# A change to a kernel

A Trainium2 kernel in raw Bass. Each change is traced through the code before it is run; then its result is given, and at the end why.

## The inputs

From the reference program:

~~~python
kernel_name = 'mk_adaln_d2_jaxref_r8_ca90e5'
~~~

The reference program's inputs, by name, type and shape:

~~~text
L0_attn_hidden_states: float32 [8, 256, 128]
L0_attn_Wq: float32 [128, 128]
L0_attn_bq: float32 [128]
L0_attn_Wv: float32 [128, 128]
L0_attn_bv: float32 [128]
L0_attn_anomaly_matrix: float32 [128, 128]
L0_ffn_router_w: float32 [128, 8]
L0_ffn_router_b: float32 [8]
L0_ffn_sw1: float32 [128, 256]
L0_ffn_sb1: float32 [256]
L0_ffn_sw2: float32 [256, 128]
L0_ffn_sb2: float32 [128]
L0_ffn_rw1: float32 [8, 128, 256]
L0_ffn_rb1: float32 [8, 256]
L0_ffn_rw2: float32 [8, 256, 128]
L0_ffn_rb2: float32 [8, 128]
L0_c: float32 [8, 128]
L0_wmod: float32 [128, 768]
L1_attn_Wq: float32 [128, 128]
L1_attn_bq: float32 [128]
L1_attn_Wk: float32 [128, 128]
L1_attn_bk: float32 [128]
L1_attn_Wv: float32 [128, 128]
L1_attn_bv: float32 [128]
L1_attn_temperature: float32 [16, 1, 1]
L1_ffn_gate_w: float32 [8, 128]
L1_ffn_w_gate: float32 [8, 128, 176]
L1_ffn_w_up: float32 [8, 128, 176]
L1_ffn_w_down: float32 [8, 176, 128]
L1_ffn_sw_gate: float32 [128, 176]
L1_ffn_sw_up: float32 [128, 176]
L1_ffn_sw_down: float32 [176, 128]
L1_ffn_shared_gate_w: float32 [1, 128]
L1_c: float32 [8, 128]
L1_wmod: float32 [128, 768]
~~~

## The kernel

This version passes the check below. Parts that the changes do not touch are left out, as marked.

~~~python
from contextlib import ExitStack
import concourse.bass as bass
from concourse import mybir
D = 128
B, S = 8, 256
TOK = B * S
NT = TOK // D
TPB = S // D
NP = B // 2
TPP = NT // NP
PT = TOK // NP
E = 8
# ... lines 13 to 17 left out
FP = C1 * D
HEADS, DH = 16, 8
HPG = 4
NG = B * HEADS // HPG
# ... lines 22 to 29 left out
def two_block_adaln(nc, a, out, scratch):
# ... lines 31 to 33 left out
    with ExitStack() as ctx:
        def sb(name, shape, dt=fp32):
            return ctx.enter_context(nc.sbuf_tensor(name, shape, dt))
        def sem(name):
            return ctx.enter_context(nc.semaphore(name))
# ... lines 39 to 45 left out
        with ExitStack() as early:
            def sb_early(name, shape, dt=fp32):
                return early.enter_context(nc.sbuf_tensor(name, shape, dt))
            PR = sb_early("PR", [128, NT, S])
            PRT = sb_early("PRT", [128, B, TPB, S])
# ... lines 51 to 54 left out
            mrow0 = sb_early("mrow0", [128, B, D])
# ... lines 56 to 66 left out
        with ExitStack() as first:
            stage0 = first.enter_context(nc.sbuf_tensor("stage0", [128, 2 * STEPS0 * D], fp32))
# ... lines 69 to 84 left out
        WH = sb("WH", [128, 3 * FP], fp32r)
        WL = sb("WL", [128, 3 * FP], fp32r)
        wmod = sb("wmod", [128, 2, 6 * D])
        act_out = wmod[:, :, :].rearrange("p l n -> p (l n)").rearrange("p (r n) -> p r n", r=3)
        cT = sb("cT", [128, 2, B]); scT = sb("scT", [128, 2, B])
        G = sb("G", [128, GR, PT])
        mrow1 = sb("mrow1", [128, B, D])
        mcol = sb("mcol", [128, 2, 6, B])
        gtmc = sb("gtmc", [128, 2, B])
# ... lines 94 to 98 left out
        nm0 = sb("nm0", [128, NT]); warm = sb("warm", [128, 1]); gr = sb("gr", [B, 2 * D]); grt = sb("grt", [B, 2 * D]); Z0 = sb("Z0", [128, NT])
# ... lines 100 to 114 left out
        P = ctx.enter_context(nc.psum_tensor("P", [128, 8, PT], fp32))
        names = ["ld_c", "ld_i", "ld_mod0", "ld_mod1", "ld_b", "ld_w0", "ld_v0", "ld_up0", "ld_down0", "ld_w1", "ld_r1", "silu_done",
                 "mod_ps", "mod_sb", "mod_done", "gates_ready", "gate_ps", "gate_sb", "rows_ready", "rows_out", "wt_clear",
# ... lines 118 to 121 left out
                 "w0_high", "w0_low", "zeroed", "stage_loaded", "w1_high", "w1_low",
# ... lines 123 to 134 left out
        ao_out = [sem(f"ao_out{b}") for b in range(B)]
        ao_in = [sem(f"ao_in{b}") for b in range(B)]
# ... lines 137 to 145 left out
        def half(p):
            return slice(TPP * (p % 2), TPP * (p % 2) + TPP)
        def summed(n):
            return min(n, NP) * STEPS0 + max(n - NP, 0) * C1
        def cols(p):
            return slice(PT * p, PT * p + PT)
        def block0(i):
            return (i + E * C0) % STEPS0
        def experts_of(n):
            i = n % C1
            rows = range(i * D, i * D + D)
            return sorted({min(r // H1, E) for r in rows})
        def gate_loads(q):
            return 1 if q < NP * E else len(experts_of(q - NP * E))
        def gates_loaded(q):
            return 16 * sum(gate_loads(m) for m in range(q % GR, q + 1, GR))
        def gates_used(q):
            return C0 * (q + 1) if q < NP * E else NP * E * C0 + q - NP * E + 1
        N_LD = {"ld_c": 3, "ld_i": 1, "ld_mod0": 1, "ld_mod1": 1, "ld_b": 7, "ld_w0": 3, "ld_v0": 2, "ld_up0": 2, "ld_down0": 2, "ld_w1": 6, "ld_r1": 2}
        @block.sync
        def _(sp):
            def load(dst, src, name):
                sp.dma_start(dst, src).then_inc(s[name], 16)
            def load_x(p):
                sp.dma_start(X[:, TPP * p:TPP * p + TPP, :],
                             a["x"].rearrange("(t p) d -> p t d", p=128)[:, TPP * p:TPP * p + TPP, :]
                             ).then_inc(ld_x[p], 16)
            load_x(0)
            load(cT[:, 0, :], a["c0T"], "ld_c")
            load(cT[:, 1, :], a["c1T"], "ld_c")
# ... lines 176 to 194 stand in the diff
            load(b1v[:, :], a["L1_attn_bv"].partition_broadcast(128), "ld_b")
            load(iota[:, :], a["iota"].partition_broadcast(128), "ld_b")
            load(rb0[:, :], a["L0_ffn_router_b"].partition_broadcast(128), "ld_b")
            load(ub0[:, :, :], a["ub0T"].rearrange("p (e c) -> p e c", c=C0), "ld_b")
            load(sb2[:, :], per_partition(a["L0_ffn_sb2"], 1), "ld_b")
            sp.wait_ge(s["pool_const"], 4)
            load(db0[0:E, :], a["L0_ffn_rb2"], "ld_b")
            sp.wait_ge(s["rows_ready"], 1)
            sp.dma_start(scratch["gr"].rearrange("l b d -> b l d"), gr[:, :].rearrange("b (l d) -> b l d", l=2)
                         ).then_inc(s["rows_out"], 16)
            sp.wait_ge(s["rows_out"], 16)
            for l, dst in ((0, mrow0), (1, mrow1)):
                sp.dma_start(dst[:, :, :].rearrange("p b d -> p (b d)"),
                             scratch["gr"][l].rearrange("b d -> (b d)").partition_broadcast(D)).then_inc(mrow_in[l], 16)
            load(w1q[:, :], a["L1_attn_Wq"], "ld_w1")
            load(w1vk[:, 0:D], a["L1_attn_Wv"], "ld_w1")
            load(w1vk[:, D:2 * D], a["L1_attn_Wk"], "ld_w1")
            load(b1q[:, :], per_partition(a["L1_attn_bq"], 1), "ld_w1")
            load(b1k, a["L1_attn_bk"].partition_broadcast(128), "ld_w1")
            load(temp[:, :], a["tempT"], "ld_w1")
            load(rw1[:, 0:E], a["gate_wT"], "ld_r1")
            load(rw1[:, E:E + 1], a["shared_gateT"], "ld_r1")
            def load_experts_1(w):
                sp.wait_ge(s["zeroed"], w + 1)
                if w < 2:
                    routed, shared = (("L1_ffn_w_gate", "L1_ffn_sw_gate"), ("L1_ffn_w_up", "L1_ffn_sw_up"))[w]
# ... lines 221 to 312 left out
            attention_out(B - 4)
            attention_out(B - 3)
# ... lines 315 to 317 left out
            attention_out(B - 2)
            attention_out(B - 1)
# ... lines 320 to 324 left out
                    gates_store(NP + p)
                gate_load(NP * E + n)
                if p >= 1 and i == 12:
                    store_rows(p - 1)
            store_rows(NP - 1)
            sp.wait_ge(stored, 16 * NP)
        @block.gpsimd
        def _(pool):
            nc.gpsimd.memset(ones[:, :], 1.0).then_inc(s["pool_const"], 1)
            nc.gpsimd.memset(mhalf[:, :], -0.5).then_inc(s["pool_const"], 1)
            nc.gpsimd.memset(phalf[:, :], 0.5).then_inc(s["pool_const"], 1)
            nc.gpsimd.memset(db0[:, :], 0.0).then_inc(s["pool_const"], 1)
            nc.gpsimd.memset(WT[:, :, :], 0.0).then_inc(s["wt_clear"], 1)
            pool.wait_ge(s["pool_const"], 4)
            def root(k, p):
                pool.wait_ge(s[f"ve_ready{k}"], p + 1)
                ts = slice(TPP * p, TPP * p + TPP)
                nc.gpsimd.tensor_tensor(rstd[:, k, ts], ve[:, k, ts], mhalf[:, 0:TPP], ALU.pow
                                        ).then_inc(s[f"rstd_ready{k}"], 1)
            def norm(p):
                pool.wait_ge(s["ss_ready"], p + 1)
                ts = slice(TPP * p, TPP * p + TPP)
                nc.gpsimd.tensor_tensor(nrm[:, ts], ss[:, ts], phalf[:, 0:TPP], ALU.pow
                                        ).then_inc(s["nrm_ready"], 1)
            def add_attention0(b):
                pool.wait_ge(s["c0_read"], b + 1)
# ... lines 351 to 361 stand in the diff
                nc.gpsimd.tensor_tensor(XL[:, p % 2, :], XT[:, cols(p)], XH[:, p % 2, :].bitcast(fp32), ALU.subtract
                                        ).then_inc(s["xl_ready"], 1)
            root(0, 0)
            root(0, 1)
            norm(0)
# ... lines 367 to 384 stand in the diff
            low_input(0, 0)
            for b in range(4, B):
                add_attention0(b)
            def low_part(u, source):
                pool.wait_ge(s["high_ready"], u + 1)
                if u >= 3:
                    pool.wait_ge(s["down_done"], u - 2)
                nc.gpsimd.tensor_tensor(hidl[:, u % 3, :], source, hidh[:, u % 3, :].bitcast(fp32), ALU.subtract
                                        ).then_inc(s["low_ready"], 1)
            for u in range(NP * STEPS0):
                p, i = divmod(u, STEPS0)
                low_part(u, act_out[:, u % 3, :] if i < C0 else hidf0[:, u % 4, :])
                if p + 1 < NP and i == 4:
                    low_input(0, p + 1)
                if p >= 1 and i == 8:
                    root(2, p - 1)
                if p + 2 < NP and i == 6:
                    root(1, p + 2)
            def clear(w):
                if w == 0:
                    pool.wait_ge(s["down_done"], summed(NP))
                    pool.wait_ge(s["low_ready"], NP * STEPS0)
                else:
                    pool.wait_ge(s["w1_low"], 4 * w)
                if w < 2:
                    nc.gpsimd.memset(stage1[:, F1:FP], 0.0).then_inc(s["zeroed"], 1)
                else:
                    nc.gpsimd.memset(stage1[:, FP - D:FP], 0.0).then_inc(s["zeroed"], 1)
            def split(w, q):
                pool.wait_ge(s["stage_loaded"], 16 * (2, 4, 7)[w])
                c = slice(q * FP // 4, (q + 1) * FP // 4)
                d = slice(w * FP + q * FP // 4, w * FP + (q + 1) * FP // 4)
                nc.gpsimd.tensor_copy(WH[:, d], stage1[:, c]).then_inc(s["w1_high"], 1)
                pool.wait_ge(s["w1_high"], 4 * w + q + 1)
                nc.gpsimd.tensor_tensor(WL[:, d], stage1[:, c], WH[:, d].bitcast(fp32), ALU.subtract
# ... lines 420 to 432 left out
            def attention_residual(b):
                ts = slice(TPB * b, TPB * b + TPB)
# ... lines 435 to 470 left out
        def _(dve):
# ... lines 472 to 483 left out
            def pair(p):
                return slice(TPP * p, TPP * p + TPP)
# ... lines 486 to 501 left out
            def ln_apply(k, p, half=None):
# ... lines 503 to 505 left out
                for t in {None: tiles(p), 0: tiles(p)[0:2], 1: tiles(p)[2:4]}[half]:
                    last = v.tensor_scalar(SC[:, t, :], X[:, t, :], mv[:, k, t, 0:1],
                                           rstd[:, k, t:t + 1], ALU.subtract, ALU.mult)
                if half != 0:
                    last.then_inc(s[f"xn_ready{k}"], 1)
            def router_logits(l, p):
# ... lines 512 to 521 left out
                v.tensor_tensor(ld[:, ts, 0:E], lg[:, ts, 0:E],
                                nmr[:, ts].unsqueeze(2).broadcast_to([128, TPP, E]), ALU.subtract
# ... lines 524 to 561 left out
                bank = (bank_y0, bank_y1)[l][p]
                for h in range(2):
                    b = 2 * p + h
                    last = v.tensor_scalar(yT[:, n % 2, h * S:(h + 1) * S], P[:, bank, h * S:(h + 1) * S],
                                           sb2[:, :] if l == 0 else 0.0, mcol[:, l, 5, b:b + 1], ALU.add, ALU.mult)
                last.then_inc(s["y_sb"], 1)
            def add_experts(l, p):
                n = NP * l + p
                dve.wait_ge(s["z_ps"], n + 1)
                v.tensor_tensor(X[:, pair(p), :], X[:, pair(p), :],
                                P[:, MISC, :].rearrange("p (t d) -> p t d", d=D), ALU.add
                                ).then_inc(s["z_read"], 1)
                dve.wait_ge(s["z_read"], n + 1)
            def kv(*ts):
                for t in ts:
                    n = t // 2
                    dve.wait_ge(s["kv_ps"], n + 1)
                    if t >= KVR:
                        dve.wait_ge(kv_out[t % KVR], 16 * (t // KVR))
                    ps = P[:, bank_kv(n), (t % 2) * 2 * D:(t % 2) * 2 * D + 2 * D]
                    v.tensor_tensor(kvf[:, t % 2, 0, :], ps[:, 0:D], b1v[:, :], ALU.add)
                    link(v.scalar_tensor_tensor(out=kvf[:, t % 2, 1, :], in0=ps[:, D:2 * D],
                                                scalar=temp[:, t % 2:t % 2 + 1], in1=b1kt[:, t % 2, :],
                                                op0=ALU.mult, op1=ALU.add))
                    link(v.tensor_copy(kvs[:, t % KVR, 0:4:2, :], kvf[:, t % 2, :, :]))
                    v.tensor_tensor(kvs[:, t % KVR, 1:4:2, :], kvf[:, t % 2, :, :],
                                    kvs[:, t % KVR, 0:4:2, :].bitcast(fp32), ALU.subtract
# ... lines 589 to 597 stand in the diff
                    last = v.tensor_scalar(mcol[:, l, m, :], mcol[:, l, m, :], 1.0, None, ALU.add)
                last.then_inc(s["mod_done"], 1)
                if k >= 1:
                    guard(mcol[:, l, 5, :], mcol[:, l, 5, :], gtmc[:, 0, :]).then_inc(s["gates_ready"], 1)
# ... lines 602 to 608 stand in the diff
                dve.wait_ge(s["ss_ps"], p + 1)
                v.tensor_copy(ss[:, pair(p)], P[:, bank_ss[p], 0:TPP]).then_inc(s["ss_ready"], 1)
            def norms(p):
                dve.wait_ge(s["nrm_ready"], p + 1)
                link(v.tensor_scalar(rn[:, pair(p)], nrm[:, pair(p)], 1e-9, None, ALU.add))
                link(v.reciprocal(rn[:, pair(p)], rn[:, pair(p)]))
                if p >= 2:
                    dve.wait_ge(s["rn_ps"], p - 1)
                v.tensor_tensor(dg[:, p % 2, :, :], ident[:, :].unsqueeze(1).broadcast_to([128, TPP, D]),
                                rn[:, pair(p)].unsqueeze(2).broadcast_to([128, TPP, D]), ALU.mult
                                ).then_inc(s["dg_ready"], 1)
            def unit_input(p):
                dve.wait_ge(s["rn_ps"], p + 1)
                v.tensor_tensor(XT[:, cols(p)], XT[:, cols(p)], P[:, bank_rn[p], :], ALU.mult
                                ).then_inc(s["xt_sb0"], 1)
            def values(p):
                dve.wait_ge(s["v0_ps"], p + 1)
                v.tensor_tensor(V[:, pair(p), :],
                                P[:, bank_v0[p], :].rearrange("p (t d) -> p t d", d=D),
                                b0v[:, :].unsqueeze(1).broadcast_to([128, TPP, D]), ALU.add).then_inc(s["v0_sb"], 1)
            def maxima0(b):
                dve.wait_ge(s["s0_ps"], b + 1)
                ts = slice(TPB * b, TPB * b + TPB)
                v.tensor_reduce(nm0[:, ts], P[:, bank_s0(b), :].rearrange("p (i t) -> p i t", i=TPB),
                                AX.X, ALU.max, negate=True).then_inc(s["nm0_ready"], 1)
            def context0(b):
                dve.wait_ge(s["c0_ps"], b + 1)
                ts = slice(TPB * b, TPB * b + TPB)
                link(v.reciprocal(nz[:, ts], Z0[:, ts]))
                link(v.tensor_tensor(nz[:, ts], nz[:, ts], nrm[:, ts], ALU.mult))
                dve.wait_ge(mrow_in[0], 16)
                if b >= 2:
                    dve.wait_ge(s["x0_ready"], b - 1)
                for i in range(TPB):
                    t = TPB * b + i
                    last = v.scalar_tensor_tensor(out=ctmp[:, b % 2, i, :], in0=P[:, bank_c0(b), i * D:(i + 1) * D],
# ... lines 645 to 650 stand in the diff
            statistics0(0)
            modulation(0)
            ln_apply(0, 0)
            statistics0(1)
            statistics0(2)
            squares_sum(0)
            ln_apply(0, 1)
            norms(0)
            ln_apply(0, 2)
            unit_input(0)
            squares_sum(1)
            statistics0(3)
            norms(1)
            ln_apply(0, 3)
            unit_input(1)
            maxima0(0)
            maxima0(1)
            gate_rows()
# ... lines 669 to 693 stand in the diff
            values(3)
            router_weights(0, 0, 0)
            router_weights(0, 0, 1)
            context0(4)
            maxima0(7)
            router_weights(0, 0, 2)
# ... lines 700 to 707 stand in the diff
                if i >= C0:
                    q = p * E + i // C0 - 1
                    dve.wait_ge(gate_in[q % GR], gates_loaded(q))
                    dve.wait_ge(s["act_ready"], u + 1)
                    if u >= 4:
                        dve.wait_ge(s["low_ready"], u - 3)
                    v.tensor_tensor(hidf0[:, u % 4, :], P[:, bank_up(u), :], G[:, q % GR, :],
                                    ALU.mult).then_inc(s["bc_read"], 1)
                if p + 1 < NP:
                    if i == 4:
                        router_logits(0, p + 1)
                    if i in (7, 9, 10):
                        router_weights(0, p + 1, (7, 9, 10).index(i))
                if p + 2 < NP:
                    if i in (1, 4):
                        ln_stats(1, p + 2, i // 4)
                    if i in (15, 16):
                        ln_apply(1, p + 2, i - 15)
                if p >= 1:
                    if i == 3:
                        gate_experts(0, p - 1)
                    if i == 5:
                        add_experts(0, p - 1)
                    if i in (6, 8):
                        ln_stats(2, p - 1, i // 2 - 3)
                    if i in (10, 11):
                        ln_apply(2, p - 1, i - 10)
                    if i == 17 and p == 1:
                        dve.wait_ge(s["ld_w1"], 16 * N_LD["ld_w1"])
# ... lines 737 to 831 left out
        def _(act):
            sc = nc.scalar
            act.wait_ge(s["ld_c"], 16 * N_LD["ld_c"])
            sc.activation(scT[:, :, :], cT[:, :, :], ACT.Silu).then_inc(s["silu_done"], 1)
# ... lines 836 to 848 left out
            def high_weights(n):
                c = slice(4 * D * n, 4 * D * n + 4 * D)
                sc.activation(WH[:, c], stage0[:, c], ACT.Copy).then_inc(s["w0_high"], 1)
# ... lines 852 to 854 left out
            def anomaly_queries(p):
                act.wait_ge(s["tq_ps"], p + 1)
                sc.activation(tqT[:, cols(p)], P[:, bank_tq[p], :], ACT.Copy, scale=D ** -0.5).then_inc(s["tq_sb"], 1)
# ... lines 858 to 873 left out
            def weights_out(l, p):
                n, n9 = NP * l + p, E + l
                act.wait_ge(s["wt_clear"], 1)
                act.wait_ge(s["wt_ps"], n + 1)
                sc.activation(WT[0:n9, p % 2, :], P[0:n9, MISC, :], ACT.Copy).then_inc(s["wt_sb"], 1)
            def numerators(b):
                act.wait_ge(s["nm0_ready"], b + 1)
                for i in range(TPB):
                    t = TPB * b + i
                    sc.activation(PR[:, t, :], P[:, bank_s0(b), i * S:(i + 1) * S], ACT.Exp,
                                  bias=nm0[:, t:t + 1], accum_out=Z0[:, t:t + 1]).then_inc(s["p0_ready"], 1)
            def numerators_back(b):
                act.wait_ge(s["pt_ps"], b + 1)
                sc.activation(PRT[:, b, :, :], P[:, bank_pt(b), :].rearrange("p (j q) -> p j q", j=TPB),
                              ACT.Copy).then_inc(s["pt_sb"], 1)
            modulate0(0)
            squares(0)
            modulate0(1)
            squares(1)
            act.wait_ge(s["ld_w0"], 16 * N_LD["ld_w0"])
            queries0(0)
            anomaly_queries(0)
            numerators(0)
            queries0(1)
            modulate0(2)
            numerators_back(0)
# ... lines 900 to 926 stand in the diff
            anomaly_queries(3)
            modulate(1, 0)
            numerators(6)
# ... lines 930 to 939 stand in the diff
            def high_part(u, source):
                if u >= 3:
                    act.wait_ge(s["down_done"], u - 2)
                sc.activation(hidh[:, u % 3, :], source, ACT.Copy).then_inc(s["high_ready"], 1)
            act.wait_ge(s["ld_b"], 16 * N_LD["ld_b"])
            act.wait_ge(s["ld_w1"], 16 * N_LD["ld_w1"])
            def high0(u):
                p, i = divmod(u, STEPS0)
                if i >= C0:
                    act.wait_ge(s["bc_read"], p * E * C0 + i - C0 + 1)
                    high_part(u, hidf0[:, u % 4, :])
                else:
                    act.wait_ge(s["act_ready"], u + 1)
                    high_part(u, act_out[:, u % 3, :])
            for u in range(NP * STEPS0):
                p, i = divmod(u, STEPS0)
                act.wait_ge(s["up_ps"], u + 1)
                e, c = divmod(block0(i), C0)
                if i < C0 and p >= 1:
                    act.wait_ge(s["low_ready"], (p - 1) * STEPS0 + C0)
                sc.activation(act_out[:, u % 3, :] if i < C0 else P[:, bank_up(u), :], P[:, bank_up(u), :], ACT.Gelu,
                              bias=ub0[:, e, c:c + 1]).then_inc(s["act_ready"], 1)
                if u >= 1:
                    high0(u - 1)
                if p + 1 < NP:
                    if i == 2:
# ... lines 966 to 1012 left out
                    act.wait_ge(s["low_ready"], base)
                sc.activation(act_out[:, n % 3, :], P[:, bank_g(n), :], ACT.Silu).then_inc(s["gact_ready"], 1)
                if n >= 1:
                    high1(n - 1)
                if n == 2:
                    weights_out(1, 1)
                if p in (1, 2):
                    if i == 2:
                        modulate(3, p + 1)
                    if i == 3:
                        high_input(1, p + 1)
                    if i == 5:
                        router_exp(1, p + 1)
                    if i == 11:
                        weights_out(1, p + 1)
            high1(NP * C1 - 1)
        @block.tensor
        def _(pe):
            mm = nc.tensor.matmul
            reader = {}
            def claim(bank, who, value):
                if bank in reader:
                    pe.wait_ge(*reader[bank])
                reader[bank] = (s[who], value)
            def split_mm(bank, w, m, xh, xl, start, stop):
                mm(P[:, bank, :], WH[:, w:w + m], xh, start=start, stop=False)
                mm(P[:, bank, :], WL[:, w:w + m], xh, start=False, stop=False)
# ... lines 1040 to 1050 stand in the diff
                       start=True, stop=True)
            def transpose_tokens(k, p, bank):
                pe.wait_ge(s[f"xn_ready{k}"], p + 1)
                claim(bank, f"xt_sb{k}", p + 1)
                for i, t in enumerate(tiles(p)):
                    last = nc.tensor.transpose(P[:, bank, i * D:(i + 1) * D], SC[:, t, :], ident[:, :])
                last.then_inc(s[f"xt_ps{k}"], 1)
            def transpose0(p):
# ... lines 1059 to 1067 stand in the diff
                pe.wait_ge(s["pool_const"], 3)
                pe.wait_ge(s["hh_ready"], 2 * p + 2)
                claim(bank_ss[p], "ss_ready", p + 1)
                for i, t in enumerate(tiles(p)):
                    last = mm(P[:, bank_ss[p], i:i + 1], HH[:, t * D:(t + 1) * D], ones[:, 0:1], start=True, stop=True)
                last.then_inc(s["ss_ps"], 1)
            def norms(p):
                pe.wait_ge(s["dg_ready"], p + 1)
                claim(bank_rn[p], "xt_sb0", p + 1)
                mm(P[:, bank_rn[p], :], ones[:, :], dg[:, p % 2, :, :].rearrange("p t d -> p (t d)"),
                   start=True, stop=True).then_inc(s["rn_ps"], 1)
            def project_q0(p):
                pe.wait_ge(s["xt_sb0"], p + 1)
                claim(bank_q0[p], "q0_sb", p + 1)
                mm(P[:, bank_q0[p], :], w0q[:, :], XT[:, cols(p)], start=True, stop=True).then_inc(s["q0_ps"], 1)
            def project_v0(p):
                claim(bank_v0[p], "v0_sb", p + 1)
                for i, t in enumerate(tiles(p)):
                    last = mm(P[:, bank_v0[p], i * D:(i + 1) * D], XT[:, t * D:(t + 1) * D], w0v[:, :],
                              start=True, stop=True)
                last.then_inc(s["v0_ps"], 1)
            def anomaly_queries(p):
                pe.wait_ge(s["q0_sb"], p + 1)
                claim(bank_tq[p], "tq_sb", p + 1)
                mm(P[:, bank_tq[p], :], w0a[:, :], qT[:, cols(p)], start=True, stop=True).then_inc(s["tq_ps"], 1)
            def scores0(b):
                pe.wait_ge(s["tq_sb"], b // 2 + 1)
                claim(bank_s0(b), "p0_ready", TPB * (b + 1))
                for i in range(TPB):
                    t = TPB * b + i
                    last = mm(P[:, bank_s0(b), i * S:(i + 1) * S], qT[:, t * D:(t + 1) * D],
                              tqT[:, b * S:(b + 1) * S], start=True, stop=True)
                last.then_inc(s["s0_ps"], 1)
            def transpose_numerators(b):
                pe.wait_ge(s["p0_ready"], TPB * (b + 1))
                claim(bank_pt(b), "pt_sb", b + 1)
# ... lines 1104 to 1108 left out
            def context0(b):
                pe.wait_ge(s["pt_sb"], b + 1)
                pe.wait_ge(s["v0_sb"], b // 2 + 1)
                claim(bank_c0(b), "c0_read", b + 1)
                for i in range(TPB):
                    for j in range(TPB):
                        last = mm(P[:, bank_c0(b), i * D:(i + 1) * D], PRT[:, b, j, i * D:(i + 1) * D],
                                  V[:, TPB * b + j, :], start=(j == 0), stop=(j == TPB - 1))
                last.then_inc(s["c0_ps"], 1)
            def route(l, p):
                n, n9, k = NP * l + p, E + l, (1, 3)[l]
                pe.wait_ge(s[f"xt_sb{k}"], p + 1)
                claim(MISC, "rd_ready", n + 1)
                for i, t in enumerate(tiles(p)):
                    last = mm(P[:, MISC, i * n9:(i + 1) * n9], XT[:, t * D:(t + 1) * D],
                              (rw0, rw1)[l][:, :], start=True, stop=True)
                last.then_inc(s["r_ps"], 1)
            def weights_back(l, p):
                n, n9 = NP * l + p, E + l
                pe.wait_ge(s["w_ready"], n + 1)
                claim(MISC, "wt_sb", n + 1)
                for i, t in enumerate(tiles(p)):
                    last = nc.tensor.transpose(P[0:n9, MISC, i * D:(i + 1) * D],
                                               W[:, TPP * (p % 2) + i, 0:n9], ident[:, :])
                last.then_inc(s["wt_ps"], 1)
            def tokens_back(l, p):
                n = NP * l + p
                pe.wait_ge(s["y_sb"], n + 1)
                claim(MISC, "z_read", n + 1)
                for i in range(TPP):
                    last = nc.tensor.transpose(P[:, MISC, i * D:(i + 1) * D], yT[:, n % 2, i * D:(i + 1) * D],
                                               ident[:, :])
                last.then_inc(s["z_ps"], 1)
            def project_q(p):
                pe.wait_ge(s["xt_sb2"], p + 1)
                claim(MISC, "q1_sb", p + 1)
                mm(P[:, MISC, :], w1q[:, :], XT[:, cols(p)], start=True, stop=True).then_inc(s["q1_ps"], 1)
            def project_kv(n):
                claim(bank_kv(n), "kvs_ready", 2 * n + 2)
                for i in range(2):
                    t = 2 * n + i
                    last = mm(P[:, bank_kv(n), i * 2 * D:(i + 1) * 2 * D], XT[:, t * D:(t + 1) * D],
                              w1vk[:, :], start=True, stop=True)
                last.then_inc(s["kv_ps"], 1)
            pe.wait_ge(s["pool_const"], 1)
            warm_up(18)
            pe.wait_ge(s["silu_done"], 1)
            modulation(0)
            warm_up(10)
            pe.wait_ge(s["ld_i"], 16 * N_LD["ld_i"])
# ... lines 1159 to 1167 stand in the diff
            project_q0(0)
            pe.wait_ge(s["ld_v0"], 16 * N_LD["ld_v0"])
            project_v0(0)
            anomaly_queries(0)
            norms(1)
            scores0(0)
# ... lines 1174 to 1182 stand in the diff
            transpose0(3)
# ... lines 1184 to 1201 stand in the diff
            scores0(5)
            project_q0(3)
            transpose_numerators(4)
            context0(3)
            anomaly_queries(3)
            transpose_tokens(1, 0, MISC)
            scores0(6)
            pe.wait_ge(s["ld_b"], 16 * N_LD["ld_b"])
            route(0, 0)
            project_v0(3)
            transpose_numerators(5)
            context0(4)
            scores0(7)
            transpose_numerators(6)
            context0(5)
            weights_back(0, 0)
            transpose_numerators(7)
            context0(6)
            context0(7)
            pe.wait_ge(s["w0_low"], -(-STEPS0 // 4))
            pe.wait_ge(s["ld_b"], 16 * N_LD["ld_b"])
            pe.wait_ge(s["ld_w1"], 16 * N_LD["ld_w1"])
            def down0(u):
                p, i = divmod(u, STEPS0)
                if u == 0:
                    pe.wait_ge(s["w0_low"], 2 * STEPS0 // 4)
                if i == 0:
                    claim(bank_y0[p], "y_sb", p + 1)
# ... lines 1230 to 1234 left out
                if i == C0:
                    pe.wait_ge(s["wt_sb"], p + 1)
                    mm(P[:, bank_y0[p], :], db0[:, :], WT[:, p % 2, :], start=False, stop=False)
            for u in range(NP * STEPS0):
# ... lines 1239 to 1241 left out
                if i < C0:
                    claim(bank_up(u), "act_ready", u + 1)
                else:
                    claim(bank_up(u), "bc_read", p * E * C0 + i - C0 + 1)
# ... lines 1246 to 1267 left out
            def scores(g, half):
# ... lines 1269 to 1271 left out
                for j in (2 * half, 2 * half + 1):
                    claim(bank_s1(g, j), "e1_ready", HPG * g + j + 1)
                    for h in range(2):
                        last = mm(P[:, bank_s1(g, j), h * S:(h + 1) * S],
# ... lines 1276 to 1278 left out
            def context(g, h):
                if h == 0:
                    claim(BANK_C1, "o1_ready", g + 1)
                    pe.wait_ge(s["qs_ready"], g + 1)
                for j in range(HPG):
                    last = mm(P[32 * j:32 * j + 32, BANK_C1, 0:S],
# ... lines 1285 to 1295 left out
            for g in range(NG):
# ... lines 1297 to 1309 left out
                if g == 9:
                    pe.wait_ge(s["ld_r1"], 16 * N_LD["ld_r1"])
# ... lines 1312 to 1322 left out
            def gate_up(n):
# ... lines 1324 to 1326 left out
                claim(bank_u(n), "bc_read", NP * E * C0 + n + 1)
                split_mm(bank_u(n), FP + i * D, D, XH[:, p % 2, :], XL[:, p % 2, :], True, True).then_inc(s["u_ps"], 1)
                claim(bank_g(n), "gact_ready", n + 1)
# ... lines 1330 to 1334 left out
            def down1(n):
                p, i = divmod(n, C1)
                u = base + n
                if i == 0:
                    claim(bank_y1[p], "y_sb", NP + p + 1)
                pe.wait_ge(s["high_ready"], u + 1)
                pe.wait_ge(s["low_ready"], u + 1)
                last = split_mm(bank_y1[p], 2 * FP + i * D, D, hidh[:, u % 3, :], hidl[:, u % 3, :],
                                i == 0, i == C1 - 1)
                last.then_inc(s["down_done"], 1)
            for n in range(NP * C1):
                p, i = divmod(n, C1)
                if n >= 1:
                    gate_up(n)
                if n >= LAG:
                    down1(n - LAG)
                if n == 2:
                    weights_back(1, 1)
                if p in (1, 2):
                    if i == 2:
                        transpose_tokens(3, p + 1, MISC)
                    if i == 4:
                        route(1, p + 1)
                    if i == 11:
                        weights_back(1, p + 1)
                if p >= 1 and i == 7:
                    tokens_back(1, p - 1)
            for n in range(NP * C1 - LAG, NP * C1):
                down1(n)
# ... lines 1364 to 1375 stand in the diff
bank_y0 = [5, 6, 5, 6]
bank_y1 = [5, 4, 5, 4]
def bank_up(u):
    return u % 4
def bank_kv(n):
    return 4 if n < 2 * NP - 3 else MISC
def bank_s0(b):
    return b % 2
def bank_pt(b):
    return 2 + b % 2
def bank_c0(b):
    return 4 + b % 2
def bank_s1(g, j):
    return 2 * ((2 * g + j // 2) % 3) + j % 2
def bank_g(n):
    return n % 2
def bank_u(n):
    return (2, 6, 3)[n % 3]
_NAMED = ["L0_wmod", "L1_wmod", "L0_attn_anomaly_matrix", "L0_attn_bq", "L0_attn_bv",
          "L0_ffn_router_w", "L0_ffn_router_b", "L0_ffn_sw1", "L0_ffn_sw2", "L0_ffn_sb2",
          "L0_ffn_rw1", "L0_ffn_rw2", "L0_ffn_rb2", "L1_attn_Wq", "L1_attn_Wk", "L1_attn_Wv",
          "L1_attn_bq", "L1_attn_bk", "L1_attn_bv", "L1_ffn_w_gate", "L1_ffn_w_up",
          "L1_ffn_w_down", "L1_ffn_sw_gate", "L1_ffn_sw_up", "L1_ffn_sw_down"]
def kernel(**inputs):
    import numpy as np
    import concourse.bacc as bacc
# ... lines 1402 to 1421 left out
    scratch = {"kv": nc.dram_tensor("kv_parts", (4, TOK, D), mybir.dt.float32, kind="Internal").ap(),
               "gr": nc.dram_tensor("gate_cols", (2, B, D), mybir.dt.float32, kind="Internal").ap(),
               "gw": nc.dram_tensor("gate_rows", (2 * NP, E + 1, PT), mybir.dt.float32, kind="Internal").ap(),
               "ao": nc.dram_tensor("attention_rows", (TOK, D), mybir.dt.float32, kind="Internal").ap()}
    two_block_adaln(nc, aps, out, scratch)
    r = run(nc, [{f"in_{n}": v for n, v in arrays.items()}], core_ids=[0])
    return r.results[0]["out"].reshape(B, S, D)
~~~

## The check

Each version is built for the chip and then run in the instruction-level simulator with its race detector on. The run must end, and the outputs must be finite and agree with the reference within bounds. A version can fail by a data race, a semaphore race, a deadlock, NaN or inf, wrong values, a read of memory that it has not written, or a refusal by the build. The simulator fills memory that was never written with NaN and refuses most reads of bytes that still belong to an earlier tile. The race detector takes semaphore waits and drains, with what follows from them, as order. Queue order serves between TensorE's matmuls and transposes, except in the row-tile case below; on another engine it does not order a compute instruction's write after an earlier compute instruction's read, whatever the distance. It also counts as data races, when nothing orders them, two engines on one PSUM bank and 32-partition quadrant, reads included; two matmuls from different row tiles of one tiling mode into one bank and quadrant; and two Pool instructions in which different Q7 cores both read or both write the same 16 partitions, the cores being counted from each operand's start partition. A wait on an engine's compute instruction covers its earlier compute instructions. Most reads of SBUF or PSUM bytes last written under another tensor's name are refused, padding included.

## Change 1, to the kernel above

~~~diff
--- before.py
+++ after.py
@@ -176,19 +176,19 @@
             load(wmod[:, 0, 0:2 * D], a["L0_wmod"][:, 0:2 * D], "ld_c")
             load(ident[:, :], a["ident"], "ld_i")
             load_x(1)
+            load_x(2)
             load(w0q[:, :], a["WqT0"], "ld_w0")
             load(b0q[:, :], per_partition(a["L0_attn_bq"], 1), "ld_w0")
             load(w0a[:, :], a["L0_attn_anomaly_matrix"], "ld_w0")
-            load_x(2)
+            load(wmod[:, 0, 2 * D:6 * D], a["L0_wmod"][:, 2 * D:6 * D], "ld_mod0")
             load(w0v[:, :], a["WvT0"], "ld_v0")
             load(b0v[:, :], a["L0_attn_bv"].partition_broadcast(128), "ld_v0")
             load_x(3)
-            load(wmod[:, 0, 2 * D:6 * D], a["L0_wmod"][:, 2 * D:6 * D], "ld_mod0")
+            load(wmod[:, 1, :], a["L1_wmod"], "ld_mod1")
             ups = stage0[:, 0:STEPS0 * D].rearrange("p (e h) -> p e h", e=E + 1)
             downs = stage0[:, STEPS0 * D:].rearrange("p (e c d) -> p e c d", e=E + 1, c=C0)
             load(ups[:, 0:E, :], a["L0_ffn_rw1"].rearrange("e d h -> d e h"), "ld_up0")
             load(ups[:, E, :], a["L0_ffn_sw1"], "ld_up0")
-            load(wmod[:, 1, :], a["L1_wmod"], "ld_mod1")
             load(downs[:, 0:E, :, :], a["L0_ffn_rw2"].rearrange("e (c p) d -> p e c d", p=128), "ld_down0")
             load(downs[:, E, :, :], a["L0_ffn_sw2"].rearrange("(c p) d -> p c d", p=128), "ld_down0")
             load(rw0[:, :], a["L0_ffn_router_w"], "ld_b")
@@ -351,11 +351,6 @@
                 ts = slice(TPB * b, TPB * b + TPB)
                 nc.gpsimd.tensor_tensor(X[:, ts, :], X[:, ts, :], ctmp[:, b % 2, :, :], ALU.add
                                         ).then_inc(s["x0_ready"], 1)
-            def low_weights(n):
-                pool.wait_ge(s["w0_high"], n + 1)
-                c = slice(4 * D * n, 4 * D * n + 4 * D)
-                nc.gpsimd.tensor_tensor(WL[:, c], stage0[:, c], WH[:, c].bitcast(fp32), ALU.subtract
-                                        ).then_inc(s["w0_low"], 1)
             def low_input(l, p):
                 n = NP * l + p
                 pool.wait_ge(s["xh_ready"], n + 1)
@@ -367,18 +362,11 @@
             root(0, 2)
             norm(1)
             root(0, 3)
-            low_weights(0)
             norm(2)
-            for n in range(1, 4):
-                low_weights(n)
             norm(3)
             add_attention0(0)
-            for n in range(4, 7):
-                low_weights(n)
             add_attention0(1)
-            low_weights(7)
             root(1, 0)
-            low_weights(8)
             for b in range(2, 4):
                 add_attention0(b)
             root(1, 1)
@@ -589,9 +577,9 @@
                                     ).then_inc(s["kvs_ready"], 1)
             def modulation(k):
                 l, m0, m1 = ((0, 0, 2), (0, 2, 6), (1, 0, 6))[k]
-                dve.wait_ge(s["mod_ps"], k + 1)
+                dve.wait_ge(s["mod_ps"], (1, 3, 3)[k])
                 v.tensor_copy(mcol[:, l, m0:m1, :],
-                              P[:, bank_mod[k], 0:(m1 - m0) * B].rearrange("p (m b) -> p m b", b=B)
+                              P[:, bank_mod[k], mod_at[k]:mod_at[k] + (m1 - m0) * B].rearrange("p (m b) -> p m b", b=B)
                               ).then_inc(s["mod_sb"], 1)
                 dve.wait_ge(s["mod_sb"], k + 1)
                 for m in ((1,), (4,), (1, 4))[k]:
@@ -602,7 +590,7 @@
                     dve.wait_ge(s["gates_ready"], k)
             def gate_rows():
                 dve.wait_ge(s["gate_ps"], 1)
-                v.tensor_copy(gr[:, :], P[0:B, BANK_ROWS, 0:2 * D]).then_inc(s["gate_sb"], 1)
+                v.tensor_copy(gr[:, :], P[0:B, bank_mod[1], ROWS_AT:ROWS_AT + 2 * D]).then_inc(s["gate_sb"], 1)
                 dve.wait_ge(s["gate_sb"], 1)
                 guard(gr[:, :], gr[:, :], grt[:, :]).then_inc(s["rows_ready"], 1)
             def squares_sum(p):
@@ -645,6 +633,11 @@
                                                   scalar=nz[:, t:t + 1], in1=mrow0[:, b, :],
                                                   op0=ALU.mult, op1=ALU.mult)
                 last.then_inc(s["c0_read"], 1)
+            def low_weights(n):
+                dve.wait_ge(s["w0_high"], n + 1)
+                c = slice(4 * D * n, 4 * D * n + 4 * D)
+                v.tensor_tensor(WL[:, c], stage0[:, c], WH[:, c].bitcast(fp32), ALU.subtract
+                                ).then_inc(s["w0_low"], 1)
             def statistics0(p):
                 dve.wait_ge(ld_x[p], 16)
                 ln_stats(0, p)
@@ -669,25 +662,31 @@
             dve.wait_ge(s["ld_v0"], 16 * N_LD["ld_v0"])
             values(0)
             squares_sum(2)
+            modulation(1)
+            values(1)
             norms(2)
             maxima0(2)
-            values(1)
+            unit_input(2)
             context0(0)
-            unit_input(2)
-            modulation(1)
             squares_sum(3)
+            low_weights(0)
             maxima0(3)
             norms(3)
             context0(1)
             modulation(2)
+            low_weights(1)
             maxima0(4)
             unit_input(3)
             ln_stats(1, 0)
+            low_weights(2)
             values(2)
             context0(2)
+            low_weights(3)
             maxima0(5)
             ln_apply(1, 0)
+            low_weights(4)
             context0(3)
+            low_weights(5)
             maxima0(6)
             dve.wait_ge(s["ld_b"], 16 * N_LD["ld_b"])
             router_logits(0, 0)
@@ -700,8 +699,11 @@
             ln_stats(1, 1)
             context0(5)
             ln_apply(1, 1)
+            low_weights(6)
             context0(6)
+            low_weights(7)
             context0(7)
+            low_weights(8)
             dve.wait_ge(s["x0_ready"], B)
             for u in range(NP * STEPS0):
                 p, i = divmod(u, STEPS0)
@@ -900,27 +902,24 @@
             squares(2)
             numerators(1)
             anomaly_queries(1)
-            act.wait_ge(s["ld_up0"], 16 * N_LD["ld_up0"])
-            high_weights(0)
             modulate0(3)
             numerators_back(1)
             squares(3)
+            act.wait_ge(s["ld_up0"], 16 * N_LD["ld_up0"])
+            high_weights(0)
             numerators(2)
             high_weights(1)
             high_weights(2)
-            high_weights(3)
             numerators(3)
             queries0(2)
             numerators_back(2)
+            high_weights(3)
+            anomaly_queries(2)
+            numerators(4)
             act.wait_ge(s["ld_down0"], 16 * N_LD["ld_down0"])
             high_weights(4)
-            anomaly_queries(2)
+            numerators_back(3)
             high_weights(5)
-            numerators(4)
-            high_weights(6)
-            numerators_back(3)
-            high_weights(7)
-            high_weights(8)
             numerators(5)
             queries0(3)
             numerators_back(4)
@@ -930,10 +929,13 @@
             router_exp(0, 0)
             numerators_back(5)
             high_input(0, 0)
+            high_weights(6)
             numerators(7)
             numerators_back(6)
+            high_weights(7)
             weights_out(0, 0)
             numerators_back(7)
+            high_weights(8)
             def queries_out(p):
                 act.wait_ge(s["q1_ps"], p + 1)
                 sc.activation(qT[:, cols(p)], P[:, MISC, :], ACT.Identity, bias=b1q[:, :]).then_inc(s["q1_sb"], 1)
@@ -1040,11 +1042,12 @@
                 return mm(P[:, bank, :], WH[:, w:w + m], xl, start=False, stop=stop)
             def modulation(k):
                 l, m0, m1 = ((0, 0, 2), (0, 2, 6), (1, 0, 6))[k]
-                claim(bank_mod[k], "mod_sb", k + 1)
                 for m in range(m0, m1):
-                    last = mm(P[:, bank_mod[k], (m - m0) * B:(m - m0 + 1) * B], wmod[:, l, m * D:(m + 1) * D],
+                    at = mod_at[k] + (m - m0) * B
+                    last = mm(P[:, bank_mod[k], at:at + B], wmod[:, l, m * D:(m + 1) * D],
                               scT[:, l, :], start=True, stop=True)
                 last.then_inc(s["mod_ps"], 1)
+                reader[bank_mod[k]] = (s["mod_sb"], min(2 * k, 2) + 1)
             def warm_up(n):
                 for _ in range(n):
                     mm(P[:, BANK_WARM, 0:2 * D], ones[:, 0:D // 2].bitcast(bf16), ones[:, :].bitcast(bf16),
@@ -1059,9 +1062,9 @@
                 transpose_tokens(0, p, bank_xt0[p])
                 reader[bank_xt0[p]] = (s["hh_ready"], 2 * p + 1)
             def gate_rows():
-                claim(BANK_ROWS, "gate_sb", 1)
                 for l in range(2):
-                    last = mm(P[0:B, BANK_ROWS, l * D:(l + 1) * D], scT[:, l, :], wmod[:, l, 2 * D:3 * D],
+                    at = ROWS_AT + l * D
+                    last = mm(P[0:B, bank_mod[1], at:at + D], scT[:, l, :], wmod[:, l, 2 * D:3 * D],
                               start=True, stop=True)
                 last.then_inc(s["gate_ps"], 1)
             def squares_sum(p):
@@ -1159,9 +1162,10 @@
             transpose0(0)
             warm_up(14)
             squares_sum(0)
-            warm_up(4)
+            pe.wait_ge(s["ld_mod0"], 16 * N_LD["ld_mod0"])
+            modulation(1)
             transpose0(1)
-            warm_up(8)
+            warm_up(5)
             norms(0)
             squares_sum(1)
             pe.wait_ge(s["ld_w0"], 16 * N_LD["ld_w0"])
@@ -1174,9 +1178,9 @@
             transpose0(2)
             project_q0(1)
             scores0(1)
-            pe.wait_ge(s["ld_mod0"], 16 * N_LD["ld_mod0"])
             pe.wait_ge(s["ld_mod1"], 16 * N_LD["ld_mod1"])
             gate_rows()
+            modulation(2)
             transpose_numerators(0)
             anomaly_queries(1)
             squares_sum(2)
@@ -1184,18 +1188,16 @@
             project_v0(1)
             transpose_numerators(1)
             scores0(2)
+            norms(2)
             context0(0)
-            norms(2)
-            modulation(1)
             squares_sum(3)
             scores0(3)
             project_q0(2)
             transpose_numerators(2)
             context0(1)
             anomaly_queries(2)
-            modulation(2)
+            norms(3)
             scores0(4)
-            norms(3)
             project_v0(2)
             transpose_numerators(3)
             context0(2)
@@ -1364,12 +1366,13 @@
             tokens_back(1, NP - 1)
 bank_xt0 = [4, 5, 5, 5]
 bank_ss = [2, 1, 2, 6]
-bank_rn = [7, 7, 7, 6]
+bank_rn = [7, 2, 7, 6]
 bank_q0 = [4, 4, 6, 7]
-bank_v0 = [3, 7, 7, 6]
+bank_v0 = [7, 7, 7, 6]
 bank_tq = [6, 6, 7, 6]
 bank_mod = [0, 3, 3]
-BANK_ROWS = 2
+mod_at = [0, 0, 4 * B]
+ROWS_AT = 2 * D
 BANK_WARM = 7
 MISC = 7
 BANK_C1 = 6
~~~

### Trace

1. Hunks in order.
   - Sync: `load_x(2)`, `ld_mod0` and `ld_mod1` move earlier; counts are unchanged.
   - Pool: `low_weights` and its nine calls go (`WL`, `w0_low`, `w0_high`).
   - DVE `modulation`: waits on `mod_ps` become (1,3,3), and the read column becomes `mod_at[k]`.
   - DVE `gate_rows`: reads `bank_mod[1]` from `ROWS_AT`, where it read `BANK_ROWS`.
   - DVE: gains `low_weights`; its call list is reordered.
   - ACT: the `high_weights` calls are spread out.
   - PE `modulation`: loses its claim and sets `reader` with `min(2 * k, 2) + 1`.
   - PE `gate_rows`: loses its claim.
   - PE: the call list is reordered.
   - Constants: `bank_rn[1]` 7 to 2, `bank_v0[0]` 3 to 7, `mod_at = [0, 0, 32]`, `ROWS_AT = 256`.

2. Loads. Does any wait count change? `ld_mod0` and `ld_mod1` keep one load of 16 each. `ld_x[2]` is its own semaphore. The destinations are disjoint: `wmod[:, 0, 2*D:6*D]` and `wmod[:, 1, :]`. Only order on the sync queue moved, and PE still waits for `ld_mod0` before `modulation(1)` and for `ld_mod1` before `gate_rows`. The second wait covers `modulation(2)` as well. Nothing is wrong here.

3. `low_weights` on DVE. It waits `w0_high >= n + 1`, reads `stage0` and `WH`, writes `WL` and increments `w0_low`. `stage0` and `WH` are SBUF tensors from partition 0, so the two inputs share a start quadrant. DVE calls n = 0 to 8 in order, and ACT calls `high_weights` 0 to 8 in order, so `w0_low` reaches 9. PE's waits ask for at most `2 * STEPS0 // 4`. Are DVE's reads ordered before Pool's `clear(0)`? `clear(0)` waits `down_done` for all of layer 0, and PE's first `down0` follows the `w0_low` wait, so DVE's reads are ordered before it. This closes.

4. Columns of bank 3. `modulation(1)` covers m = 2..5 at columns 0 to 31. `modulation(2)` covers m = 0..5 at 32 + 8m, columns 32 to 79. `gate_rows` writes 256 to 511 on partitions 0 to 7. The columns are disjoint and 512 fp32 is one bank. Every matmul is a whole group (`start=True, stop=True`), so cleared written-bits spoil no open accumulation. The values stay intact; access by two engines is a separate question.

5. Banks 2 and 7. `norms(1)` on PE claims bank 2, whose reader is `("ss_ready", 1)` from `squares_sum(0)`, and leaves `("xt_sb0", 2)`. `transpose_numerators(0)` claims bank 2 after `norms(1)`, and so waits for `unit_input(1)`. `project_v0(0)` claims bank 7 after `norms(0)` and waits `xt_sb0 >= 1`, which DVE `unit_input(0)` gives. These moves are ordered by `claim`.

6. First PE trip through bank 3. `modulation(1)` writes it with no claim; is there an earlier user? `bank_v0[0]` is now 7, and among the printed calls nothing earlier uses bank 3. `mod_ps` becomes 2. DVE `modulation(1)` waits for 3, so it does not read while `modulation(2)` writes.

7. Now `gate_rows` beside its new neighbour. PE issues `wait ld_mod1`, `gate_rows()`, `modulation(2)`. The last matmul of `gate_rows` does `last.then_inc(s["gate_ps"], 1)`. Then six matmuls of `modulation(2)` write `P[:, bank_mod[2], ...]`, bank 3, in all quadrants including 0. On DVE, after `maxima0(1)`, come `dve.wait_ge(s["gate_ps"], 1)` and the `tensor_copy` from `P[0:B, bank_mod[1], ...]`: bank 3, quadrant 0.

8. Does anything order that copy against `modulation(2)`? From PE to DVE, `gate_ps >= 1` covers `gate_rows` and earlier PE work only, while `modulation(2)` is later. The preceding DVE wait, `s0_ps >= 2` in `maxima0(1)`, names `scores0(1)`, earlier still. `mod_ps >= 3` is awaited only in DVE `modulation(1)`, after `values(0)` and `squares_sum(2)`, hence after the copy. From DVE to PE, `modulation(2)` has no wait at all; its claim was deleted, and `gate_sb` is no longer in any reader. So a TensorE write and a VectorE read meet in one bank and quadrant unordered. The Trainium skill's PSUM page says bank and quadrant must be guarded, not addresses, so the disjoint columns do not help. The old code kept the rows in bank 2. This is a data race.

9. The reader value. Both k = 1 and k = 2 leave `reader[3] = ("mod_sb", 3)`. The next claim of bank 3 is `transpose_numerators(1)`, since `bank_pt(1)` is 3, so PE waits for `mod_sb >= 3`. Who brings the third increment? DVE `modulation(2)`, which comes after `maxima0(2)`, `context0(0)` and `context0(1)`. `maxima0(2)` waits `s0_ps >= 3`, from PE `scores0(2)`, which is queued behind `transpose_numerators(1)`.

10. Values on that trip: DVE `modulation(0)` gives `mod_sb` 1, and `modulation(1)` gives 2. `values(1)` gets `v0_ps` 2 from `project_v0(1)`, ahead of the stuck PE wait. DVE then stops at `maxima0(2)` at the latest, and PE stops at `mod_sb >= 3`. That cycle closes on every schedule, so a hang is a second fault behind the race.

11. ACT order. `high_weights(6)` comes after `high_input(0, 0)` and needs only `ld_down0`, already awaited before `high_weights(4)`. Its consumers on DVE come later in the same order. No further fault appears here.

12. Weighing. The unordered pair in bank 3, DVE's `gr` copy and PE `modulation(2)`, executes before either engine reaches the cycle of steps 9 and 10, and no printed wait orders it on any schedule. The hang is equally certain but is met later, at `transpose_numerators(1)` on PE and `maxima0(2)` on DVE. A detector that checks accesses as they run should report the bank 3 conflict first. The remaining doubt is whether the hang is reported ahead of it.

Verdict before the run: it fails with a data race (chance of passing: 2 in 100).

### Result

The version failed with a data race.

~~~text
PsumBankConflict: PSUM bank conflict (core 0): DVE READ(P) and the earlier PE WRITE(P) both use PSUM bank 3, partitions 0-31, and nothing orders them: the earlier instruction is PE instruction #94 and engine DVE is only synchronized with PE instructions through #88.
Prior Instruction I-4486 :  PE Matmult out=[dt.float32@P_set+1608:[[4096, 128], [1, 8]]] in=[dt.float32@scT_set+8:[[16, 128], [1, 8]], dt.float32@wmod_set+1408:[[1536, 128], [1, 128]]] start_tensor_calc=True stop_tensor_calc=True tile_size=(128, 128) tile_position=(0, 0)  update:S[mod_ps]++1
Current Instruction I-1330 : DVE TensorCopy wait:S[gate_ps]>=1 out=[dt.float32@gr_set:[[256, 8], [1, 256]]] in=[dt.float32@P_set+1792:[[4096, 8], [1, 256]]]  update:S[gate_sb]++1
~~~

## Trying a fix

Step 8 found it: write #94 at P+1608 is column 72 of bank 3, the last matmul of `modulation(2)`; the copy at P+1792 is column 256, and `gate_ps` reaches only #88. Steps 9 and 10 give the hang behind it, mended too.

~~~diff
--- before.py
+++ after.py
@@ -664,4 +664,5 @@
             squares_sum(2)
             modulation(1)
+            modulation(2)
             values(1)
             norms(2)
@@ -674,5 +675,4 @@
             norms(3)
             context0(1)
-            modulation(2)
             low_weights(1)
             maxima0(4)
@@ -1180,6 +1180,6 @@
             scores0(1)
             pe.wait_ge(s["ld_mod1"], 16 * N_LD["ld_mod1"])
+            modulation(2)
             gate_rows()
-            modulation(2)
             transpose_numerators(0)
             anomaly_queries(1)
~~~

With `gate_rows` last on PE, `gate_ps >= 1` covers all writes to bank 3 before DVE reads. DVE's `modulation(2)` now precedes `maxima0(2)`, so `mod_sb` reaches 3 without `scores0(2)`, and that count covers all three DVE reads before `transpose_numerators(1)`. All counts stay. The remaining risk is a left-out line: the memory of `stage0` may be reused under an order that the Pool version of `low_weights` supplied. Passing is likely. Chance of passing: 85 in 100.

The patched version passed the check.

The run confirms that the pair in bank 3 is now ordered and that no hang is left in the simulator; the patched version was not run on a chip. It cures the fault and keeps the packing. The `gr` copy can no longer overlap `modulation(2)` on PE. A PE wait for `gate_sb` before `modulation(2)` would be another place. No run tested the PE hunk or the DVE move alone.

## Why change 1 failed

The rule, in the check and on the PSUM page of the Trainium skill, goes by bank and quadrant, not by column. In the kernel before the change the rows sat in bank 2 under `claim(BANK_ROWS, "gate_sb", 1)`.

For the wait cycle read from the code, the rule is that an increment which a claim awaits may not stand behind a wait on work queued after that claim.

The result on a chip can be wrong too: the PSUM page reports `PSUM_COLLISION` and wrong read data when such accesses overlap.

The trace in hindsight. Steps 7 and 8 decided it. One detail of step 8 is wrong: `mod_ps` 3 is awaited in DVE `modulation(2)` as well as in `modulation(1)`, but both stand after the copy, so its conclusion holds. The result settles the doubt of step 12: the bank conflict was reported ahead of the hang.

The cycle in steps 9 and 10 is sound on the printed code, but no run showed it. The patched version does not have it, since DVE `modulation(2)` now comes before `maxima0(2)`.

To carry over. When separate results are packed into one PSUM bank and a claim is dropped, check that every PE write into that bank and quadrant, whichever columns it names, is either covered by the reader's wait or made to wait for the read. Also check that the shared semaphore value the next claim needs is raised before the reader waits on work queued behind that claim.
